# Transformer decoder layer: self-attention, cross-attention and a top-1 expert feed-forward

A Trainium2 kernel in raw Bass, and a series of changes to it. Each change is traced through the code, then its result is given.

The kernel runs in two blocks: `attention` covers self-attention, cross-attention, two layer norms and the router, and `experts` sorts tokens into expert slots, applies the chosen expert and scatters the normalised rows to `out`. Attention is a software pipeline of rounds from -2 to `B`, in which round `i` ends batch `i - 1`, runs the cross-attention scores of batch `i`, projects batch `i + 1` and does the self-attention of batch `i + 2`; rounds 2 to 5 are two trips of a `Fori` with two unrolled rounds each. Two shared PSUM banks, `psX` and `psY`, pass small results from the tensor engine to the vector and scalar engines, ordered by the counters `filled` and `taken`. The cross-attention query and key are split into high and low F32R parts, sent through DRAM to be restacked into `kst` and `qst`, which have two halves each. Most other hand-overs are ordered by a semaphore of their own, whose count grows linearly with the round or tile.

## The inputs

The reference program's inputs, by name, type and shape:

~~~text
x: float32 [8, 256, 128]
ctx_1024: float32 [8, 512, 128]
L0_attn_Wq: float32 [128, 128]
L0_attn_bq: float32 [128]
L0_attn_Wk: float32 [128, 128]
L0_attn_bk: float32 [128]
L0_attn_Wv: float32 [128, 128]
L0_attn_bv: float32 [128]
L0_attn_Wo: float32 [128, 128]
L0_attn_bo: float32 [128]
L0_xattn_Wq: float32 [128, 128]
L0_xattn_bq: float32 [128]
L0_xattn_Wk: float32 [128, 128]
L0_xattn_bk: float32 [128]
L0_xattn_Wv: float32 [128, 128]
L0_xattn_bv: float32 [128]
L0_xattn_Wo: float32 [128, 128]
L0_xattn_bo: float32 [128]
L0_ffn_router_w: float32 [8, 128]
L0_ffn_gate_w: float32 [8, 352, 128]
L0_ffn_up_w: float32 [8, 352, 128]
L0_ffn_down_w: float32 [8, 128, 352]
~~~

## The kernel

This version passes the check below.

~~~python
from contextlib import ExitStack
import concourse.bass as bass
from concourse import mybir
F32 = mybir.dt.float32
F32R = mybir.dt.float32r
I32 = mybir.dt.int32
U32 = mybir.dt.uint32
ALU = mybir.AluOpType
ACT = mybir.ActivationFunctionType
AX = mybir.AxisListType
P = 128
LN_EPS = 1e-5
H, E = 16, 8
G, J = 4, 4
SCALE = 1.0 / float(E) ** 0.5
CEILING = 30.0
CH = 16
END = ("T0", "T1", "aT", "y2", "x2T", "lg")
PROJ = ("k2", "q2", "v2", "nq", "nk")
SELF = ("qk1", "v1", "s1", "p1T", "o1", "y1", "x1T")
SLOTS = {0: (("k2", "Y"),), 1: (("q2", "X"), ("T0", "X"), ("T1", "Y")), 2: (("qk1", "X"),), 3: (("v2", "Y"), ("aT", "X")),
         4: (("v1", "Y"),), 5: (("y2", "X"),), 6: (("s1", "Y"),), 7: (("nq", "X"),), 8: (("p1T", "Y"),), 9: (("nk", "X"),),
         10: (("o1", "Y"),), 11: (("x2T", "X"), ("y1", "Y")), 12: (("lg", "X"),), 14: (("x1T", "Y"),)}
ORDER = tuple(s for n in range(CH) for s in SLOTS.get(n, ()))
BANK = dict(ORDER)
LOOP = (2, 6)
def parts(i, B):
    return (END if 1 <= i <= B else ()) + (PROJ if 0 <= i + 1 < B else ()) + (SELF if 0 <= i + 2 < B else ())
def fill_numbers(B):
    at, count = {}, {"X": 0, "Y": 0}
    for i in range(-2, B + 1):
        for step, bank in ORDER:
            if step in parts(i, B):
                count[bank] += 1
                at[step, i] = count[bank]
    return at
def wait_apart(eng, w, sem, count):
    if not isinstance(count, int):
        count = eng.snap(count)
    eng.wait_ge(w["sem"], w["n"])
    eng.wait_ge(sem, count)
def attention(nc, ctx, w, io):
    B, S, D = io["x"].shape
    SC = io["ctxT"].shape[1] // B
    QT, KT = S // P, SC // P
    x_t = io["x"].rearrange("b (t p) d -> b p t d", p=P)
    at = fill_numbers(B)
    lo, hi = LOOP
    def number(step, i, back=0):
        if isinstance(i, int):
            return at[step, i - back]
        first = at[step, lo - back]
        each = at[step, lo + 1] - at[step, lo]
        return first + each * (i - lo)
    for step, _ in ORDER:
        for back in (0, 1):
            assert all(at[step, n - back] - at[step, lo - back] == (at[step, lo + 1] - at[step, lo]) * (n - lo)
                       for n in range(lo, hi))
    def sb(name, shape, dt=F32):
        return ctx.enter_context(nc.sbuf_tensor(name, shape, dt))
    def sem(name):
        return ctx.enter_context(nc.semaphore(name))
    xTb = sb("xTb", [P, S])
    xrow = sb("xrow", [P, QT, D])
    xb = sb("xb", [P, QT, D])
    qkT1 = sb("qkT1", [P, 2, S])
    v1 = sb("v1", [P, QT, D])
    negmax1 = sb("negmax1", [P, QT])
    shift1 = sb("shift1", [P, QT])
    p1 = sb("p1", [P, QT, S])
    sum1 = sb("sum1", [P, QT])
    rsum1 = sb("rsum1", [P, QT])
    p1T = sb("p1T", [P, QT, S])
    o1T = sb("o1T", [P, S])
    t1 = sb("t1", [P, QT, D])
    st1 = sb("st1", [P, QT, 6])
    mv1 = sb("mv1", [P, QT, 2])
    ve1 = sb("ve1", [P, QT])
    rstd1 = sb("rstd1", [P, QT])
    x1 = sb("x1", [P, QT, D])
    x1b = sb("x1b", [P, B, QT, D])
    x1T = sb("x1T", [P, S])
    ctxb = sb("ctxb", [P, SC])
    qsplit = sb("qsplit", [P, 2, S], F32R)
    ksplit = sb("ksplit", [P, 2, SC], F32R)
    sq = sb("sq", [P, S], F32R)
    sk = sb("sk", [P, SC], F32R)
    kst = sb("kst", [P, 2, G, SC], F32R)
    qrep = sb("qrep", [P, G, S])
    qst = sb("qst", [P, 2, G, J, S], F32R)
    vaug = sb("vaug", [P, 2, KT, H, 32])
    NP2 = 4
    p2 = sb("p2", [P, NP2, J * S])
    oS = sb("oS", [P, G, S])
    rden = sb("rden", [P, QT, H])
    att = sb("att", [P, QT, H, E])
    aT = sb("aT", [P, S])
    t2 = sb("t2", [P, QT, D])
    st2 = sb("st2", [P, QT, 6])
    mv2 = sb("mv2", [P, QT, 2])
    ve2 = sb("ve2", [P, QT])
    rstd2 = sb("rstd2", [P, QT])
    x2s = sb("x2s", [P, QT, D])
    x2T = sb("x2T", [P, S])
    half = sb("half", [P, QT])
    qd = nc.dram_tensor("q_parts", [2, P, S], F32).ap()
    kd = nc.dram_tensor("k_parts", [2, P, SC], F32).ap()
    psS = ctx.enter_context(nc.psum_tensor("psS", [P, 2, J * S], F32))
    psO = ctx.enter_context(nc.psum_tensor("psO", [P, G, S], F32))
    psX = ctx.enter_context(nc.psum_tensor("psX", [P, 512], F32))
    psY = ctx.enter_context(nc.psum_tensor("psY", [P, 512], F32))
    ps = {"X": psX, "Y": psY}
    filled = {"X": sem("X_filled"), "Y": sem("Y_filled")}
    taken = {"X": sem("X_taken"), "Y": sem("Y_taken")}
    xT_in, xrow_in, ctx_in = sem("xT_in"), sem("xrow_in"), sem("ctx_in")
    xb_ready, rstd1_ready, x1b_ready, rstd2_ready, x2_stored = (
        sem(n) for n in ("xb_ready", "rstd1_ready", "x1b_ready", "rstd2_ready", "x2_stored"))
    negmax_ready, shift_ready, rsum_ready = sem("negmax_ready"), sem("shift_ready"), sem("rsum_ready")
    t1_ready, st1_ready, mv1_ready, ve1_ready, x1_ready = (
        sem(n) for n in ("t1_ready", "st1_ready", "mv1_ready", "ve1_ready", "x1_ready"))
    t2_ready, st2_ready, mv2_ready, ve2_ready, x2_ready = (
        sem(n) for n in ("t2_ready", "st2_ready", "mv2_ready", "ve2_ready", "x2_ready"))
    qhigh_ready, khigh_ready, rden_ready = sem("qhigh_ready"), sem("khigh_ready"), sem("rden_ready")
    sq_ready, sk_ready = sem("sq_ready"), sem("sk_ready")
    heads_ready, vaug_cleared = sem("heads_ready"), sem("vaug_cleared")
    kd_in, qd_in, kst_in, qrep_in, qst_ready = (sem(n) for n in ("kd_in", "qd_in", "kst_in", "qrep_in", "qst_ready"))
    scores_done, probs_ready, pv_done, o_taken = (sem(n) for n in ("scores_done", "probs_ready", "pv_done", "o_taken"))
    block = ctx.enter_context(nc.Block())
    def rounds(eng, one):
        for i in range(-2, lo):
            one(i, i % 2, parts(i, B))
        with eng.Fori(0, (hi - lo) // 2) as r:
            for p in range(2):
                one(lo + p + 2 * r, p, parts(lo, B))
        for i in range(hi, B + 1):
            one(i, i % 2, parts(i, B))
    @block.sync
    def _(sp):
        for dst, src in w["loads"]:
            sp.dma_start(dst, src).then_inc(w["sem"], 16)
        def one(i, p, steps):
            later = not isinstance(i, int) or i > -2
            if "qk1" in steps:
                if later:
                    sp.wait_ge(filled["Y"], number("v1", i, 1))
                sp.dma_start(xTb[:], io["xT"][:, bass.ds((i + 2) * S, S)]).then_inc(xT_in, 16)
                if later:
                    sp.wait_ge(xb_ready, i + 2)
                sp.dma_start(xrow[:], x_t[bass.ds(i + 2, 1)].rearrange("b p t d -> p (b t) d")).then_inc(xrow_in, 16)
            if isinstance(i, int) and i == 0:
                sp.wait_ge(w["empty_ready"], 3)
                for dst, src in w["background"]:
                    sp.dma_start(dst, src).then_inc(w["background_in"], 16)
            if "k2" in steps:
                if not isinstance(i, int) or i > -1:
                    sp.wait_ge(filled["Y"], number("v2", i, 1))
                sp.dma_start(ctxb[:], io["ctxT"][:, bass.ds((i + 1) * SC, SC)]).then_inc(ctx_in, 16)
                q = 1 - p
                if not isinstance(i, int) or i >= 0:
                    wait_apart(sp, w, kst_in, 64 * (i + 1))
                    sp.wait_ge(qrep_in, 64 * (i + 1))
                sp.wait_ge(taken["Y"], number("k2", i))
                sp.dma_start(kd.rearrange("c p s -> p c s"), ksplit[:].bitcast(F32)).then_inc(kd_in, 16)
                sp.wait_ge(taken["X"], number("q2", i))
                sp.dma_start(qd.rearrange("c p s -> p c s"), qsplit[:].bitcast(F32)).then_inc(qd_in, 16)
                wait_apart(sp, w, kd_in, 16 * (i + 2))
                if not isinstance(i, int) or i >= 1:
                    sp.wait_ge(scores_done, CH * i)
                for c in range(4):
                    sp.dma_start(kst[32 * c:32 * c + 32, q].bitcast(F32),
                                 kd[c % 2].rearrange("(g r) s -> r g s", g=G)).then_inc(kst_in, 16)
                sp.wait_ge(qd_in, 16 * (i + 2))
                if not isinstance(i, int) or i >= 0:
                    sp.wait_ge(qst_ready, i + 1)
                for c in range(4):
                    sp.dma_start(qrep[32 * c:32 * c + 32],
                                 qd[c // 2].rearrange("(g r) s -> r g s", g=G)).then_inc(qrep_in, 16)
        rounds(sp, one)
    @block.tensor
    def _(pe):
        def mm(out_, l, r, start=True, stop=True, **k):
            return nc.tensor.matmul(out_, l, r, start=start, stop=stop, **k)
        def step(name, i, p):
            bank = ps[BANK[name]]
            fill = number(name, i)
            if not isinstance(fill, int) or fill > 1:
                pe.wait_ge(taken[BANK[name]], fill - 1)
            if name == "qk1":
                pe.wait_ge(xT_in, 16 * (i + 3))
                mm(bank[:, 0:S], w["wqk1"][:, 0], xTb[:])
                last = mm(bank[:, S:2 * S], w["wqk1"][:, 1], xTb[:])
            elif name == "v1":
                for n in range(QT):
                    last = mm(bank[:, n * D:(n + 1) * D], xTb[:, n * P:(n + 1) * P], w["wv1"][:])
            elif name == "s1":
                pe.wait_ge(taken["X"], number("qk1", i))
                for n in range(QT):
                    last = mm(bank[:, n * S:(n + 1) * S], qkT1[:, 0, n * P:(n + 1) * P], qkT1[:, 1, :])
            elif name == "p1T":
                for kt in range(QT):
                    for n in range(QT):
                        last = nc.tensor.transpose(bank[:, kt * S + n * P:kt * S + (n + 1) * P],
                                                   p1[:, n, kt * P:(kt + 1) * P], w["ident"])
            elif name == "o1":
                for kt in range(QT):
                    last = mm(bank[:, 0:S], v1[:, kt, :], p1T[:, kt, :], start=kt == 0, stop=kt == QT - 1)
            elif name == "y1":
                for n in range(QT):
                    last = mm(bank[:, n * D:(n + 1) * D], o1T[:, n * P:(n + 1) * P], w["wo1"][:])
            elif name == "x1T":
                pe.wait_ge(x1_ready, i + 3)
                for n in range(QT):
                    last = nc.tensor.transpose(bank[:, n * P:(n + 1) * P], x1[:, n, :], w["ident"])
            elif name == "q2":
                pe.wait_ge(taken["Y"], number("x1T", i, 1))
                last = mm(bank[:, 0:S], w["wq2"][:], x1T[:])
            elif name == "k2":
                pe.wait_ge(ctx_in, 16 * (i + 2))
                last = mm(bank[:], w["wk2"][:], ctxb[:])
            elif name == "v2":
                for n in range(KT):
                    last = mm(bank[:, n * D:(n + 1) * D], ctxb[:, n * P:(n + 1) * P], w["wv2"][:])
            elif name == "nq":
                pe.wait_ge(sq_ready, i + 2)
                last = mm(bank[:, 0:S], w["heads"][:], sq[:])
            elif name == "nk":
                pe.wait_ge(sk_ready, i + 2)
                last = mm(bank[:], w["heads"][:], sk[:])
            elif name in ("T0", "T1"):
                n = int(name == "T1")
                pe.wait_ge(o_taken, 2 * i)
                for g in range(G):
                    last = nc.tensor.transpose(bank[:, g * P:(g + 1) * P], oS[:, g, n * P:(n + 1) * P], w["ident"])
            elif name == "aT":
                pe.wait_ge(taken["Y"], number("T1", i))
                for n in range(QT):
                    last = nc.tensor.transpose(bank[:, n * P:(n + 1) * P], att[:, n].rearrange("p h e -> p (h e)"), w["ident"])
            elif name == "y2":
                pe.wait_ge(taken["X"], number("aT", i))
                for n in range(QT):
                    last = mm(bank[:, n * D:(n + 1) * D], aT[:, n * P:(n + 1) * P], w["wo2"][:])
            elif name == "x2T":
                pe.wait_ge(x2_ready, i)
                for n in range(QT):
                    last = nc.tensor.transpose(bank[:, n * P:(n + 1) * P], x2s[:, n, :], w["ident"])
            else:
                pe.wait_ge(taken["X"], number("x2T", i))
                for n in range(QT):
                    last = mm(bank[:, 8 * n:8 * n + 8], x2T[:, n * P:(n + 1) * P], w["router"][:])
            last.then_inc(filled[BANK[name]], 1)
        def scores(i, p, c):
            g, kt = c // KT, c % KT
            if c == 0:
                pe.wait_ge(kst_in, 64 * (i + 1))
                pe.wait_ge(qst_ready, i + 1)
            if c >= 2 or not isinstance(i, int) or i > 0:
                pe.wait_ge(probs_ready, CH * i + c - 1)
            for jj in range(J // 2):
                last = mm(psS[:, c % 2, jj * 2 * S:(jj + 1) * 2 * S], kst[:, p, g, kt * P:(kt + 1) * P],
                          qst[:, p, g, 2 * jj:2 * jj + 2, :])
            last.then_inc(scores_done, 1)
        def times_v(i, p, c):
            g, kt = c // KT, c % KT
            if c % 8 == 0 and (not isinstance(i, int) or i > 0):
                pe.wait_ge(o_taken, 2 * i - 1 + c // 8)
            pe.wait_ge(probs_ready, CH * i + c + 1)
            for j in range(J):
                last = mm(psO[32 * j:32 * j + 32, g, :], vaug[:, p, kt, G * g + j, :], p2[:, c % NP2, j * S:(j + 1) * S],
                          start=kt == 0, stop=kt == KT - 1, tile_position=(0, 32 * j), skip_group_check=True)
            last.then_inc(pv_done, 1)
        def one(i, p, steps):
            cross = not isinstance(i, int) or 0 <= i < B
            for c in range(CH):
                if cross and c + 1 < CH:
                    scores(i, p, c + 1)
                if cross and c == CH - 1 and "k2" in steps:
                    scores(i + 1, 1 - p, 0)
                for name, _ in SLOTS.get(c, ()):
                    if name in steps:
                        step(name, i, p)
                if cross:
                    times_v(i, p, c)
            if isinstance(i, int) and i == -1:
                scores(0, 0, 0)
        pe.wait_ge(w["sem"], w["n"])
        pe.wait_ge(heads_ready, 1)
        pe.wait_ge(vaug_cleared, 2)
        rounds(pe, one)
    @block.scalar
    def _(act):
        def one(i, p, steps):
            cross = not isinstance(i, int) or 0 <= i < B
            for c in range(CH):
                if cross:
                    act.wait_ge(scores_done, CH * i + c + 1)
                    if c >= NP2 or not isinstance(i, int) or i > 0:
                        act.wait_ge(pv_done, CH * i + c + 1 - NP2)
                    nc.scalar.activation(p2[:, c % NP2, :], psS[:, c % 2, :], ACT.Exp, scale=SCALE,
                                         bias=-CEILING).then_inc(probs_ready, 1)
                if c == 3 and "qk1" in steps:
                    act.wait_ge(filled["X"], number("qk1", i))
                    nc.scalar.activation(qkT1[:, 0, :], psX[:, 0:S], ACT.Identity, bias=w["bcol"][:, 0:1])
                    nc.scalar.activation(qkT1[:, 1, :], psX[:, S:2 * S], ACT.Identity,
                                         bias=w["bcol"][:, 1:2]).then_inc(taken["X"], 1)
                if c == 7 and "s1" in steps:
                    act.wait_ge(shift_ready, i + 3)
                    for n in range(QT):
                        last = nc.scalar.activation(p1[:, n, :], psY[:, n * S:(n + 1) * S], ACT.Exp, scale=SCALE,
                                                    bias=shift1[:, n:n + 1], accum_out=sum1[:, n:n + 1])
                    last.then_inc(taken["Y"], 1)
        act.wait_ge(w["sem"], w["n"])
        rounds(act, one)
    @block.vector
    def _(dve):
        V = nc.vector
        def read(name, i):
            dve.wait_ge(filled[BANK[name]], number(name, i))
            return ps[BANK[name]]
        def took(name, ins):
            ins.then_inc(taken[BANK[name]], 1)
        def split(name, i, dst, n, bias, high_ready):
            bank = read(name, i)
            V.tensor_scalar(dst[:, 0, :], bank[:, 0:n], bias, None, ALU.add).then_inc(high_ready, 1)
            dve.wait_ge(high_ready, i + 2)
            took(name, V.scalar_tensor_tensor(dst[:, 1, :], bank[:, 0:n], bias, dst[:, 0, :].bitcast(F32),
                                              ALU.add, ALU.subtract))
        def statistics(src, src_ready, st, st_ready, mv, mv_ready, ve, ve_ready, count):
            dve.wait_ge(src_ready, count)
            for n in range(QT):
                last = V.bn_stats(st[:, n, :], src[:, n, :])
            last.then_inc(st_ready, 1)
            wait_apart(dve, w, st_ready, count)
            for n in range(QT):
                last = V.bn_aggr(mv[:, n, :], st[:, n, :])
            last.then_inc(mv_ready, 1)
            dve.wait_ge(mv_ready, count)
            V.tensor_scalar(ve[:], mv[:, :, 1], LN_EPS, None, ALU.add).then_inc(ve_ready, 1)
        def outputs(half, count):
            dve.wait_ge(pv_done, count)
            V.tensor_copy(oS[:, 2 * half:2 * half + 2], psO[:, 2 * half:2 * half + 2]).then_inc(o_taken, 1)
        def step(name, i, p):
            if name == "k2":
                if not isinstance(i, int) or i >= 0:
                    dve.wait_ge(kd_in, 16 * (i + 1))
                    dve.wait_ge(sk_ready, i + 1)
                split("k2", i, ksplit, SC, w["bcol"][:, 3:4], khigh_ready)
            elif name == "q2":
                if not isinstance(i, int) or i >= 0:
                    dve.wait_ge(qd_in, 16 * (i + 1))
                    dve.wait_ge(sq_ready, i + 1)
                split("q2", i, qsplit, S, w["bcol"][:, 2:3], qhigh_ready)
            elif name in ("T0", "T1"):
                n = int(name == "T1")
                T = read(name, i)[:].rearrange("p (h c) -> p h c", c=32)
                V.reciprocal(rden[:, n, :], T[:, :, E]).then_inc(rden_ready, 1)
                dve.wait_ge(rden_ready, 2 * i - 1 + n)
                took(name, V.tensor_tensor(att[:, n], T[:, :, 0:E], rden[:, n, :].unsqueeze(2).broadcast_to([P, H, E]), ALU.mult))
            elif name == "v2":
                if not isinstance(i, int) or i > 0:
                    dve.wait_ge(pv_done, CH * i)
                bank = read(name, i)
                took(name, V.tensor_tensor(vaug[:, 1 - p, :, :, 0:E], bank[:].rearrange("p (t h e) -> p t h e", t=KT, h=H),
                                           w["bv2"][:].rearrange("p (h e) -> p h e", h=H).unsqueeze(1).broadcast_to([P, KT, H, E]),
                                           ALU.add))
            elif name == "aT":
                took(name, V.tensor_copy(aT[:], read(name, i)[:, 0:S]))
            elif name == "v1":
                took(name, V.tensor_tensor(v1[:], read(name, i)[:, 0:QT * D].rearrange("p (t d) -> p t d", t=QT),
                                           w["bv1"][:].unsqueeze(1).broadcast_to([P, QT, D]), ALU.add))
            elif name == "y2":
                bank = read(name, i)
                dve.wait_ge(x1b_ready, i)
                V.tensor_tensor(t2[:], bank[:, 0:QT * D].rearrange("p (t d) -> p t d", t=QT), x1b_of(i - 1), ALU.add).then_inc(t2_ready, 1)
                dve.wait_ge(t2_ready, i)
                dve.sem_inc(taken[BANK[name]], 1)
                statistics(t2, t2_ready, st2, st2_ready, mv2, mv2_ready, ve2, ve2_ready, i)
            elif name == "s1":
                bank = read(name, i)
                V.tensor_reduce(negmax1[:], bank[:].rearrange("p (t k) -> p t k", t=QT), AX.X, ALU.max,
                                negate=True).then_inc(negmax_ready, 1)
                dve.wait_ge(negmax_ready, i + 3)
                V.tensor_scalar(shift1[:], negmax1[:], SCALE, None, ALU.mult).then_inc(shift_ready, 1)
            elif name == "nq":
                took(name, V.tensor_reduce(w["qnorm"][:, bass.ds(i + 1, 1)], read(name, i)[:, 0:S], AX.X, ALU.max))
            elif name == "nk":
                took(name, V.tensor_reduce(w["knorm"][:, bass.ds(i + 1, 1)], read(name, i)[:], AX.X, ALU.max))
            elif name == "p1T":
                bank = read(name, i)
                V.reciprocal(rsum1[:], sum1[:]).then_inc(rsum_ready, 1)
                took(name, V.tensor_copy(p1T[:].rearrange("p t d -> p (t d)"), bank[:]))
            elif name == "o1":
                took(name, V.tensor_copy(o1T[:], read(name, i)[:, 0:S]))
            elif name == "x2T":
                took(name, V.tensor_copy(x2T[:], read(name, i)[:, 0:S]))
            elif name == "y1":
                bank = read(name, i)
                dve.wait_ge(xb_ready, i + 3)
                dve.wait_ge(rsum_ready, i + 3)
                for n in range(QT):
                    last = V.scalar_tensor_tensor(t1[:, n, :], bank[:, n * D:(n + 1) * D], rsum1[:, n:n + 1], xb[:, n, :],
                                                  ALU.mult, ALU.add)
                last.then_inc(t1_ready, 1)
                dve.wait_ge(t1_ready, i + 3)
                dve.sem_inc(taken[BANK[name]], 1)
                statistics(t1, t1_ready, st1, st1_ready, mv1, mv1_ready, ve1, ve1_ready, i + 3)
            elif name == "lg":
                took(name, V.tensor_copy(w["logits"][:, bass.ds(QT * (i - 1), QT), :],
                                         read(name, i)[:, 0:8 * QT].rearrange("p (t e) -> p t e", t=QT)))
            elif name == "x1T":
                dve.wait_ge(rstd1_ready, i + 3)
                if not isinstance(i, int) or i > -2:
                    dve.wait_ge(x1b_ready, i + 2)
                for n in range(QT):
                    last = V.tensor_scalar(x1[:, n, :], t1[:, n, :], mv1[:, n, 0:1], rstd1[:, n:n + 1], ALU.subtract, ALU.mult)
                last.then_inc(x1_ready, 1)
                took(name, V.tensor_copy(x1T[:], read(name, i)[:, 0:S]))
        def x1b_of(b):
            return x1b[:, bass.ds(b, 1)].rearrange("p b t d -> p (b t) d")
        def one(i, p, steps):
            cross = not isinstance(i, int) or 0 <= i < B
            if not isinstance(i, int) or i >= 1:
                outputs(1, CH * i)
            for c in range(CH):
                for name, _ in SLOTS.get(c, ()):
                    if name in steps and name != "qk1":
                        step(name, i, p)
                if c == 6 and "y2" in steps:
                    dve.wait_ge(rstd2_ready, i)
                    if not isinstance(i, int) or i >= 2:
                        dve.wait_ge(x2_stored, i - 1)
                    for n in range(QT):
                        last = V.tensor_scalar(x2s[:, n, :], t2[:, n, :], mv2[:, n, 0:1], rstd2[:, n:n + 1], ALU.subtract, ALU.mult)
                    last.then_inc(x2_ready, 1)
                if c == 9 and cross:
                    outputs(0, CH * i + 8)
        dve.wait_ge(w["sem"], w["n"])
        V.tensor_copy(w["heads"][:], w["same_head"]).then_inc(heads_ready, 1)
        rounds(dve, one)
    @block.gpsimd
    def _(pool):
        Q = nc.gpsimd
        def one(i, p, steps):
            if "qk1" in steps:
                pool.wait_ge(xrow_in, 16 * (i + 3))
                if not isinstance(i, int) or i > -2:
                    pool.wait_ge(t1_ready, i + 2)
                Q.tensor_tensor(xb[:], xrow[:], w["bo1"][:].unsqueeze(1).broadcast_to([P, QT, D]), ALU.add).then_inc(xb_ready, 1)
            if "k2" in steps:
                if not isinstance(i, int) or i >= 0:
                    pool.wait_ge(filled["X"], number("nk", i, 1))
                pool.wait_ge(khigh_ready, i + 2)
                Q.tensor_tensor(sk[:], ksplit[:, 0, :].bitcast(F32), ksplit[:, 0, :].bitcast(F32), ALU.mult).then_inc(sk_ready, 1)
                pool.wait_ge(qhigh_ready, i + 2)
                Q.tensor_tensor(sq[:], qsplit[:, 0, :].bitcast(F32), qsplit[:, 0, :].bitcast(F32), ALU.mult).then_inc(sq_ready, 1)
            if "y2" in steps:
                pool.wait_ge(ve2_ready, i)
                Q.tensor_tensor(rstd2[:], ve2[:], half[:], ALU.pow).then_inc(rstd2_ready, 1)
            if "k2" in steps:
                pool.wait_ge(qrep_in, 64 * (i + 2))
                if not isinstance(i, int) or i >= 1:
                    wait_apart(pool, w, scores_done, CH * i)
                for j in range(J):
                    last = Q.tensor_scalar(qst[:, 1 - p, :, j, :], qrep[:], w["place"][:, j:j + 1], 1.0, ALU.mult, ALU.mult)
                last.then_inc(qst_ready, 1)
            if "y2" in steps:
                pool.wait_ge(x2_ready, i)
                Q.tensor_copy(w["x2"][:, bass.ds(QT * (i - 1), QT), 0:D], x2s[:]).then_inc(x2_stored, 1)
            if "qk1" in steps:
                pool.wait_ge(ve1_ready, i + 3)
                Q.tensor_tensor(rstd1[:], ve1[:], half[:], ALU.pow).then_inc(rstd1_ready, 1)
                pool.wait_ge(x1_ready, i + 3)
                Q.tensor_tensor(x1b_of(i + 2), x1[:], w["bo2"][:].unsqueeze(1).broadcast_to([P, QT, D]), ALU.add).then_inc(x1b_ready, 1)
        def x1b_of(b):
            return x1b[:, bass.ds(b, 1)].rearrange("p b t d -> p (b t) d")
        Q.memset(vaug[:, :, :, :, E:32], 0.0).then_inc(vaug_cleared, 1)
        pool.wait_ge(vaug_cleared, 1)
        Q.memset(vaug[:, :, :, :, E:E + 1], 1.0).then_inc(vaug_cleared, 1)
        Q.memset(half[:], -0.5)
        Q.memset(w["empty"][:, 0:D], 0.0).then_inc(w["empty_ready"], 1)
        Q.memset(w["empty"][:, D:D + 4].bitcast(I32), B * S).then_inc(w["empty_ready"], 1)
        Q.iota(w["x2"][:, :, D:D + 4].bitcast(I32), [[P, B * QT], [0, 4]], base=0, channel_multiplier=1).then_inc(w["empty_ready"], 1)
        pool.wait_ge(w["sem"], w["n"])
        rounds(pool, one)
        pool.wait_ge(x2_stored, B)
def experts(nc, ctx, w, io):
    out = io["out"].rearrange("b s d -> (b s) d")
    NTOK, D = out.shape
    NT, NE, F = NTOK // P, w["logits"].shape[2], w["gu"].shape[2] // 2
    NS = w["slots"].shape[0] // P
    FC = w["down"].shape[2]
    tail = F - (FC - 1) * P
    def sb(name, shape, dt=F32):
        return ctx.enter_context(nc.sbuf_tensor(name, shape, dt))
    def sem(name):
        return ctx.enter_context(nc.semaphore(name))
    top = sb("top", [P, NT])
    is_top = sb("is_top", [P, NT, NE])
    rank = sb("rank", [P, NT, NE])
    first = sb("first", [P, NT])
    chosen = sb("chosen", [P, NT, NE])
    total = sb("total", [P, NE, NT])
    upto = sb("upto", [P, NE, NT])
    before = sb("before", [P, NE, NT])
    over = sb("over", [P, NE, NT])
    tiles = sb("tiles", [P, NE])
    ends = sb("ends", [P, NE])
    base = sb("base", [P, NE])
    local = sb("local", [P, NT, NE])
    place = sb("slot_all", [P, NT, NE])
    mine = sb("slot_mine", [P, NT, NE])
    slot_f = sb("slot_f", [P, NT])
    slot = sb("slot", [P, NT], U32)
    past = sb("past", [P, NS, NE])
    expert_f = sb("expert_f", [P, NS])
    expert = sb("expert", [P, NS], I32)
    xs = sb("xs", [P, 2, D + 4])
    xsT = sb("xsT", [P, 2, P])
    silu = sb("silu", [P, 2, F])
    hid = sb("hid", [P, 2, FC * P])
    hidT = sb("hidT", [P, 2, FC, P])
    t3 = sb("t3", [P, 2, D])
    st3 = sb("st3", [P, 2, 6])
    mv3 = sb("mv3", [P, 2, 2])
    ve3 = sb("ve3", [P, 2])
    rstd3 = sb("rstd3", [P, 2])
    y3 = sb("y3", [P, 2, D])
    half3 = sb("half3", [P, 1])
    psX = ctx.enter_context(nc.psum_tensor("psXs", [P, 512], F32))
    psG = ctx.enter_context(nc.psum_tensor("psG", [P, 2, 512], F32))
    psU = ctx.enter_context(nc.psum_tensor("psU", [P, 2, 512], F32))
    psH = ctx.enter_context(nc.psum_tensor("psH", [P, 512], F32))
    psY = ctx.enter_context(nc.psum_tensor("psYs", [P, 2, 512], F32))
    routed, chosen_ready, counted = sem("routed"), sem("chosen_ready"), sem("counted")
    slot_ready, expert_ready, scattered = sem("slot_ready"), sem("expert_ready"), sem("scattered")
    xs_in = [sem("even_tile_in"), sem("odd_tile_in")]
    xT_done, xT_taken, gu_done, silu_ready = (sem(n) for n in ("xs_turned", "xsT_ready", "gu_done", "silu_ready"))
    hid_ready, hT_done, hT_taken, y_done, t3_ready = (sem(n) for n in ("hid_ready", "hid_turned", "hidT_ready", "y_done", "t3_ready"))
    st3_ready, mv3_ready, ve3_ready, rstd3_ready, y3_ready = (
        sem(n) for n in ("st3_ready", "mv3_ready", "ve3_ready", "rstd3_ready", "y3_ready"))
    stored = [sem("even_stored"), sem("odd_stored")]
    hid_cleared, half_set = sem("hid_cleared"), sem("half_set")
    c = w["route_consts"]
    block = ctx.enter_context(nc.Block())
    tile_rows = w["slots"].rearrange("(s p) c -> s p c", p=P)
    def pairs(eng, one, n, lead):
        loops = (n - lead - 2) // 2
        for s in range(lead):
            one(s, s % 2, s // 2)
        with eng.Fori(0, loops) as r:
            for k in range(2):
                one(lead + k + 2 * r, k, lead // 2 + r)
        for s in range(lead + 2 * loops, n):
            one(s, s % 2, s // 2)
    def at_least(eng, s, low, sem_, count):
        if not isinstance(s, int) or s >= low:
            eng.wait_ge(sem_, count)
    @block.vector
    def _(dve):
        V = nc.vector
        steps = [0]
        def link(ins):
            steps[0] += 1
            ins.then_inc(routed, 1)
            dve.wait_ge(routed, steps[0])
        def by_expert(a):
            return a.unsqueeze(1).broadcast_to([P, NT, NE])
        V.memset(hid[:], 0.0).then_inc(hid_cleared, 1)
        link(V.tensor_reduce(top[:], w["logits"][:], AX.X, ALU.max))
        link(V.tensor_tensor(is_top[:], w["logits"][:], top[:].unsqueeze(2).broadcast_to([P, NT, NE]), ALU.is_equal))
        link(V.tensor_tensor(rank[:], is_top[:], by_expert(c["rank"]), ALU.mult))
        link(V.tensor_reduce(first[:], rank[:], AX.X, ALU.max))
        V.tensor_tensor(chosen[:], rank[:], first[:].unsqueeze(2).broadcast_to([P, NT, NE]), ALU.is_equal).then_inc(chosen_ready, 1)
        dve.wait_ge(counted, 1)
        link(V.tensor_copy(total[:], psU[:, 0, 0:NT * NE].rearrange("p (t e) -> p e t", t=NT)))
        flat = lambda a: a.rearrange("p e t -> p (e t)")
        link(V.tensor_tensor_scan(flat(upto[:]), c["within"], flat(total[:]), 0.0, ALU.mult, ALU.add))
        link(V.tensor_tensor(before[:], upto[:], total[:], ALU.subtract))
        link(V.tensor_tensor(over[:], upto[:, :, NT - 1:NT].broadcast_to([P, NE, NT]),
                             c["steps"].unsqueeze(1).broadcast_to([P, NE, NT]), ALU.is_gt))
        link(V.tensor_reduce(tiles[:], over[:], AX.X, ALU.add))
        link(V.tensor_tensor_scan(ends[:], c["ones8"], tiles[:], 0.0, ALU.mult, ALU.add))
        link(V.tensor_tensor(base[:], ends[:], tiles[:], ALU.subtract))
        link(V.tensor_tensor(local[:], psG[:, 0, 0:NT * NE].rearrange("p (t e) -> p t e", t=NT),
                             before[:].rearrange("p e t -> p t e"), ALU.add))
        link(V.scalar_tensor_tensor(place[:], by_expert(base[:]), float(P), local[:], ALU.mult, ALU.add))
        link(V.tensor_tensor(mine[:], place[:], chosen[:], ALU.mult))
        link(V.tensor_reduce(slot_f[:], mine[:], AX.X, ALU.add))
        V.tensor_copy(slot[:], slot_f[:]).then_inc(slot_ready, 1)
        link(V.tensor_tensor(past[:], ends[:].unsqueeze(1).broadcast_to([P, NS, NE]),
                             c["tile"].unsqueeze(2).broadcast_to([P, NS, NE]), ALU.is_le))
        link(V.tensor_reduce(expert_f[:], past[:], AX.X, ALU.add))
        V.tensor_scalar(expert[:], expert_f[:], float(NE - 1), None, ALU.min).then_inc(expert_ready, 1)
        def one(s, p, h):
            dve.wait_ge(silu_ready, s + 1)
            at_least(dve, s, 2, hT_done, s - 1)
            V.tensor_tensor(hid[:, p, 0:F], silu[:, p, :], psU[:, p, 0:F], ALU.mult).then_inc(hid_ready, 1)
            if not isinstance(s, int) or s >= 1:
                finish(s - 1, 1 - p, h - 1 + p)
        def finish(s, p, h):
            dve.wait_ge(y_done, s + 1)
            V.tensor_tensor(t3[:, p], psY[:, p, 0:D], xs[:, p, 0:D], ALU.add).then_inc(t3_ready, 1)
            dve.wait_ge(t3_ready, s + 1)
            V.bn_stats(st3[:, p], t3[:, p]).then_inc(st3_ready, 1)
            wait_apart(dve, w, st3_ready, s + 1)
            V.bn_aggr(mv3[:, p], st3[:, p]).then_inc(mv3_ready, 1)
            dve.wait_ge(mv3_ready, s + 1)
            V.tensor_scalar(ve3[:, p:p + 1], mv3[:, p, 1:2], LN_EPS, None, ALU.add).then_inc(ve3_ready, 1)
            dve.wait_ge(rstd3_ready, s + 1)
            at_least(dve, s, 2, stored[p], 16 * h)
            V.tensor_scalar(y3[:, p], t3[:, p], mv3[:, p, 0:1], rstd3[:, p:p + 1], ALU.subtract, ALU.mult).then_inc(y3_ready, 1)
        pairs(dve, one, NS, 2)
        finish(NS - 1, (NS - 1) % 2, (NS - 1) // 2)
    @block.tensor
    def _(pe):
        def mm(out_, l, r, start=True, stop=True):
            return nc.tensor.matmul(out_, l, r, start=start, stop=stop)
        pe.wait_ge(chosen_ready, 1)
        one_hot = chosen[:].rearrange("p t e -> p (t e)")
        mm(psG[:, 0, 0:NT * NE], c["earlier"], one_hot)
        mm(psU[:, 0, 0:NT * NE], c["ones"], one_hot).then_inc(counted, 1)
        pe.wait_ge(expert_ready, 1)
        pe.wait_ge(w["background_in"], 16 * len(w["background"]))
        def turn(s, p, h):
            pe.wait_ge(xs_in[p], 16 * (h + 1))
            at_least(pe, s, 1, xT_taken, s)
            nc.tensor.transpose(psX[:, 0:P], xs[:, p, 0:D], w["ident"]).then_inc(xT_done, 1)
        def down(s, p, e):
            for n in range(FC):
                k = P if n < FC - 1 else tail
                last = mm(psY[:, p, 0:D], hidT[0:k, p, n, :], w["down"][0:k, bass.ds(e, 1), n, :].rearrange("k e n -> k (e n)"),
                          start=n == 0, stop=n == FC - 1)
            last.then_inc(y_done, 1)
        def one(s, p, h):
            e = pe.value_load(expert[0:1, bass.ds(s, 1)], min_val=0, max_val=NE - 1)
            pe.wait_ge(xT_taken, s + 1)
            at_least(pe, s, 2, hid_ready, s - 1)
            for n, bank in ((0, psG), (1, psU)):
                last = mm(bank[:, p, 0:F], xsT[:, p, :], w["gu"][:, bass.ds(e, 1), n * F:(n + 1) * F].rearrange("k e n -> k (e n)"))
            last.then_inc(gu_done, 1)
            if not isinstance(s, int) or s + 1 < NS:
                turn(s + 1, 1 - p, h + p)
            pe.wait_ge(hid_ready, s + 1)
            at_least(pe, s, 1, hT_taken, s)
            if isinstance(s, int) and s == 0:
                pe.wait_ge(hid_cleared, 1)
            for n in range(FC):
                last = nc.tensor.transpose(psH[:, n * P:(n + 1) * P], hid[:, p, n * P:(n + 1) * P], w["ident"])
            last.then_inc(hT_done, 1)
            pe.wait_ge(hT_taken, s + 1)
            at_least(pe, s, 2, t3_ready, s - 1)
            down(s, p, e)
        turn(0, 0, 0)
        pairs(pe, one, NS, 2)
    @block.scalar
    def _(act):
        def one(s, p, h):
            act.wait_ge(xT_done, s + 1)
            at_least(act, s, 2, gu_done, s - 1)
            nc.scalar.activation(xsT[:, p, :], psX[:, 0:P], ACT.Identity).then_inc(xT_taken, 1)
            act.wait_ge(gu_done, s + 1)
            at_least(act, s, 2, hid_ready, s - 1)
            nc.scalar.activation(silu[:, p, :], psG[:, p, 0:F], ACT.Silu).then_inc(silu_ready, 1)
            act.wait_ge(hT_done, s + 1)
            at_least(act, s, 2, y_done, s - 1)
            nc.scalar.activation(hidT[:, p].rearrange("p n t -> p (n t)"), psH[:, 0:FC * P], ACT.Identity).then_inc(hT_taken, 1)
        pairs(act, one, NS, 2)
    @block.sync
    def _(sp):
        def one(s, p, h):
            at_least(sp, s, 2, stored[p], 16 * h)
            sp.dma_start(xs[:, p], tile_rows[bass.ds(s, 1)].rearrange("s p c -> p (s c)")).then_inc(xs_in[p], 16)
        sp.wait_ge(scattered, 16 * NT)
        pairs(sp, one, NS, 2)
    @block.gpsimd
    def _(pool):
        nc.gpsimd.memset(half3[:], -0.5).then_inc(half_set, 1)
        pool.wait_ge(half_set, 1)
        pool.wait_ge(slot_ready, 1)
        pool.wait_ge(w["background_in"], 16 * len(w["background"]))
        for t in range(NT):
            nc.gpsimd.indirect_dma_start(out=w["slots"], out_offset=bass.IndirectOffsetOnAxis(ap=slot[:, t:t + 1], axis=0),
                                         in_=w["x2"][:, t, :], in_offset=None).then_inc(scattered, 16)
        def one(s, p, h):
            pool.wait_ge(ve3_ready, s + 1)
            nc.gpsimd.tensor_tensor(rstd3[:, p:p + 1], ve3[:, p:p + 1], half3[:], ALU.pow).then_inc(rstd3_ready, 1)
            wait_apart(pool, w, y3_ready, s + 1)
            nc.gpsimd.indirect_dma_start(out=out, out_offset=bass.IndirectOffsetOnAxis(ap=xs[:, p, D:D + 1].bitcast(U32), axis=0),
                                         in_=y3[:, p, :], in_offset=None, bounds_check=NTOK - 1,
                                         oob_is_err=False).then_inc(stored[p], 16)
        pairs(pool, one, NS, 2)
        for p in range(2):
            pool.wait_ge(stored[p], 16 * ((NS + 1 - p) // 2))
def decoder_layer(nc, x, xT, ctxT, Wq1, bq1, Wk1, bk1, Wv1, bv1, Wo1, bo1, Wq2, bq2, Wk2, bk2, Wv2, bv2, Wo2, bo2,
                  routerT, gate_up, down, shape_consts, out):
    B, S, D = x.shape
    NT = B * S // P
    NE, F = down.shape[0], down.shape[1]
    NS = NT + NE - 1
    io = {"x": x, "xT": xT, "ctxT": ctxT, "out": out}
    with ExitStack() as whole:
        def sb(name, shape, dt=F32):
            return whole.enter_context(nc.sbuf_tensor(name, shape, dt))
        w = {"wqk1": sb("wqk1", [P, 2, D]), "bcol": sb("bcol", [P, 4]), "heads": sb("heads", [P, P], F32R),
             "shape_consts": sb("shape_consts_sb", [P, shape_consts.shape[1]]), "router": sb("router", [P, NE])}
        for n in ("wv1", "wo1", "wq2", "wk2", "wv2", "wo2", "bv1", "bv2", "bo1", "bo2"):
            w[n] = sb(n + "_sb", [P, D])
        cs = w["shape_consts"]
        at = [0]
        def const(n):
            at[0] += n
            return cs[:, at[0] - n:at[0]]
        w["ident"], w["same_head"], w["place"] = const(P), const(P), const(J)
        w["route_consts"] = {"earlier": const(P), "ones": const(P), "within": const(NE * NT), "rank": const(NE),
                             "ones8": const(NE), "steps": const(NT), "tile": const(NS)}
        assert at[0] == shape_consts.shape[1]
        w["qnorm"], w["knorm"] = sb("qnorm", [P, B]), sb("knorm", [P, B])
        w["logits"] = sb("logits", [P, NT, NE])
        w["x2"] = sb("x2", [P, NT, D + 4])
        w["empty"] = sb("empty", [P, D + 4])
        w["gu"] = sb("gu", [P, NE, 2 * F])
        w["down"] = sb("down_sb", [P, NE, -(-F // P), D])
        w["slots"] = nc.dram_tensor("slots", [NS * P, D + 4], F32).ap()
        loads = [(w["wqk1"][:, 0], Wq1), (w["wqk1"][:, 1], Wk1), (cs[:], shape_consts)]
        loads += [(w["bcol"][:, n:n + 1], b.rearrange("(p a) -> p a", a=1)) for n, b in enumerate((bq1, bk1, bq2, bk2))]
        loads += [(w[n][:], a) for n, a in (("wv1", Wv1), ("wo1", Wo1), ("wq2", Wq2), ("wk2", Wk2), ("wv2", Wv2), ("wo2", Wo2))]
        loads += [(w[n][:], b.rearrange("(a p) -> a p", a=1).broadcast_to([P, D]))
                  for n, b in (("bv1", bv1), ("bv2", bv2), ("bo1", bo1), ("bo2", bo2))]
        loads += [(w["router"][:], routerT)]
        w["loads"], w["n"] = loads, 16 * len(loads)
        whole_tiles = F // P * P
        w["background"] = [(w["gu"][:], gate_up)]
        w["background"] += [(w["down"][:, :, n, :], down[:, n * P:(n + 1) * P, :].rearrange("e k n -> k e n")) for n in range(F // P)]
        w["background"] += [(w["down"][0:F - whole_tiles, :, F // P, :], down[:, whole_tiles:, :].rearrange("e k n -> k e n")),
                            (w["slots"].rearrange("(s p) c -> p s c", p=P), w["empty"][:].unsqueeze(1).broadcast_to([P, NS, D + 4]))]
        w["sem"] = whole.enter_context(nc.semaphore("weights_in"))
        w["background_in"] = whole.enter_context(nc.semaphore("background_in"))
        w["empty_ready"] = whole.enter_context(nc.semaphore("empty_ready"))
        with ExitStack() as ctx:
            attention(nc, ctx, w, io)
        with ExitStack() as ctx:
            experts(nc, ctx, w, io)
def _laid_out(x, ctx_1024, **inputs):
    import numpy as np
    plain = np.ascontiguousarray
    B, S, D = x.shape
    NE, F, _ = inputs["L0_ffn_gate_w"].shape
    NT = B * S // P
    out = {"x": plain(x), "xT": plain(x.reshape(B * S, D).T), "ctxT": plain(ctx_1024.reshape(-1, D).T)}
    for layer, tag in (("attn", "1"), ("xattn", "2")):
        for n in ("q", "k", "v", "o"):
            out["W" + n + tag] = plain(inputs[f"L0_{layer}_W{n}"])
            out["b" + n + tag] = plain(inputs[f"L0_{layer}_b{n}"])
    out["routerT"] = plain(inputs["L0_ffn_router_w"].T)
    gate_up = np.concatenate([inputs["L0_ffn_gate_w"], inputs["L0_ffn_up_w"]], axis=1)
    out["gate_up"] = plain(gate_up.transpose(2, 0, 1))
    out["down"] = plain(inputs["L0_ffn_down_w"].transpose(0, 2, 1))
    p = np.arange(P)
    parts_ = [
        np.eye(P),
        p[:, None] // E == p[None, :] // E,
        p[:, None] % 32 // E == np.arange(J)[None, :],
        p[:, None] < p[None, :],
        np.ones((P, P)),
        np.tile(np.arange(NE * NT) % NT != 0, (P, 1)),
        np.tile(np.arange(NE, 0, -1), (P, 1)),
        np.ones((P, NE)),
        np.tile(np.arange(NT) * P, (P, 1)),
        np.tile(np.arange(NT + NE - 1), (P, 1)),
    ]
    out["shape_consts"] = np.concatenate([a.astype(np.float32) for a in parts_], axis=1)
    return out
def kernel(**inputs):
    import numpy as np
    import concourse.bacc as bacc
    from concourse.bass_utils import run_bass_kernel_spmd
    nc = bacc.Bacc("TRN2", target_bir_lowering=False, num_devices=1)
    arrays = _laid_out(**{k: np.asarray(v) for k, v in inputs.items()})
    args = {n: nc.dram_tensor(n, a.shape, mybir.dt.from_np(a.dtype), kind="ExternalInput").ap() for n, a in arrays.items()}
    shape = inputs["x"].shape
    out = nc.dram_tensor("out", shape, F32, kind="ExternalOutput").ap()
    decoder_layer(nc, out=out, **args)
    r = run_bass_kernel_spmd(nc, [arrays], core_ids=[0])
    return r.results[0]["out"]
~~~

## The check

Each version is built for the chip and then run in the instruction-level simulator with its race detector on. The run must end, and the outputs must be finite and agree with the reference within bounds. A version can fail by a data race (a PSUM bank conflict among them), a semaphore race, a deadlock, NaN or inf, wrong values, a read of memory that it has not written, or a refusal by the build. The simulator fills memory that was never written with NaN and refuses most reads of bytes that still belong to an earlier tile.

## Change 1, to the kernel above

~~~diff
--- before.py
+++ after.py
@@ -163,7 +163,7 @@
                 sp.dma_start(kd.rearrange("c p s -> p c s"), ksplit[:].bitcast(F32)).then_inc(kd_in, 16)
                 sp.wait_ge(taken["X"], number("q2", i))
                 sp.dma_start(qd.rearrange("c p s -> p c s"), qsplit[:].bitcast(F32)).then_inc(qd_in, 16)
-                wait_apart(sp, w, kd_in, 16 * (i + 2))
+                sp.wait_ge(kd_in, 16 * (i + 2))
                 if not isinstance(i, int) or i >= 1:
                     sp.wait_ge(scores_done, CH * i)
                 for c in range(4):
@@ -329,7 +329,7 @@
             for n in range(QT):
                 last = V.bn_stats(st[:, n, :], src[:, n, :])
             last.then_inc(st_ready, 1)
-            wait_apart(dve, w, st_ready, count)
+            dve.wait_ge(st_ready, count)
             for n in range(QT):
                 last = V.bn_aggr(mv[:, n, :], st[:, n, :])
             last.then_inc(mv_ready, 1)
~~~

The change replaces `wait_apart` with a plain `wait_ge` for `kd_in` on the sync queue and for `st_ready` in `statistics`. Two things are to be checked: whether the wait on `kd_in` and its neighbours can be built with counts held in registers inside `Fori`, and whether each `bn_aggr` starts only after the `bn_stats` writes it reads from `st` have completed.

The sync queue writes `kd` once per round from round -1 to `B - 2`, each time with `then_inc(kd_in, 16)`, so round `i` waits for `16 * (i + 2)`: 64 to 112 for rounds 2 to 5. Inside `Fori` this count and the next one, in `sp.wait_ge(scores_done, CH * i)`, are register expressions. Some lines above, the same queue already places `sp.wait_ge(qrep_in, 64 * (i + 1))` directly before `sp.wait_ge(taken["Y"], number("k2", i))`. The new pair has the form of that pair, so it can be built.

In `statistics` the `bn_stats` instructions write `st`, and the last of them carries `then_inc(st_ready, 1)`. The increment fires when that instruction completes, and VectorE's queue is strict FIFO, so it covers every `n`. One increment per call meets `count`, which is `i + 3` for `st1` from round -2 and `i` for `st2` from round 1. The dropped wait on `weights_in` was already met at the head of the queue. Each `bn_aggr` reads finished statistics.

Verdict: it passes the check.

Result: the version passed the check.

## Change 2, to the kernel above

~~~diff
--- before.py
+++ after.py
@@ -156,16 +156,19 @@
                     sp.wait_ge(filled["Y"], number("v2", i, 1))
                 sp.dma_start(ctxb[:], io["ctxT"][:, bass.ds((i + 1) * SC, SC)]).then_inc(ctx_in, 16)
                 q = 1 - p
+                k2_taken, q2_taken, loaded, kd_count, scored = (
+                    n if isinstance(n, int) else sp.snap(n)
+                    for n in (number("k2", i), number("q2", i), 64 * (i + 1), 16 * (i + 2), CH * i))
                 if not isinstance(i, int) or i >= 0:
-                    wait_apart(sp, w, kst_in, 64 * (i + 1))
-                    sp.wait_ge(qrep_in, 64 * (i + 1))
-                sp.wait_ge(taken["Y"], number("k2", i))
+                    sp.wait_ge(kst_in, loaded)
+                    sp.wait_ge(qrep_in, loaded)
+                sp.wait_ge(taken["Y"], k2_taken)
                 sp.dma_start(kd.rearrange("c p s -> p c s"), ksplit[:].bitcast(F32)).then_inc(kd_in, 16)
-                sp.wait_ge(taken["X"], number("q2", i))
+                sp.wait_ge(taken["X"], q2_taken)
                 sp.dma_start(qd.rearrange("c p s -> p c s"), qsplit[:].bitcast(F32)).then_inc(qd_in, 16)
-                wait_apart(sp, w, kd_in, 16 * (i + 2))
+                sp.wait_ge(kd_in, kd_count)
                 if not isinstance(i, int) or i >= 1:
-                    sp.wait_ge(scores_done, CH * i)
+                    sp.wait_ge(scores_done, scored)
                 for c in range(4):
                     sp.dma_start(kst[32 * c:32 * c + 32, q].bitcast(F32),
                                  kd[c % 2].rearrange("(g r) s -> r g s", g=G)).then_inc(kst_in, 16)
~~~

The change computes five wait counts of the sync queue's k2 section first, snapping those that depend on the loop register, and replaces its two `wait_apart` calls with `wait_ge`. Two things are to be checked: whether the snapped counts of both unrolled rounds fit the sync engine's registers, and whether each wait on `kst_in`, `kd_in` and `scores_done` receives the count of its own round.

Inside `Fori`, `k2_taken`, `q2_taken`, `loaded`, `kd_count` and `scored` are expressions on `r`, and each passes through `sp.snap(n)`. Their last uses are the waits on `taken["Y"]`, `taken["X"]`, `qrep_in`, `kd_in` and `scores_done`, all in the same k2 section. The round with `p = 1` computes its own five only after these. Five snapped values are live at the peak beside the loop counter, and `bacc.Bacc` allocates registers, so the second round can take what the first has released.

The snaps stand in the loop body and are taken anew on each trip. In the order of the names, round 2 gets 32, 19, 192, 64 and 32; round 3 gets 41, 28, 256, 80 and 48. Four `kst` loads add 64 per round from round -1, so `64 * (i + 1)` covers all earlier loads. One `kd` write adds 16, giving `16 * (i + 2)`. `CH * i` means that batch `i - 1`, the last reader of `kst[:, q]`, has finished its scores. Each wait holds the count of its own round.

Verdict: it passes the check.

Result: the version passed the check.

## Change 3, on top of change 2

~~~diff
--- before.py
+++ after.py
@@ -461,9 +461,10 @@
             if "k2" in steps:
                 pool.wait_ge(qrep_in, 64 * (i + 2))
                 if not isinstance(i, int) or i >= 1:
-                    wait_apart(pool, w, scores_done, CH * i)
+                    pool.wait_ge(scores_done, CH * i)
                 for j in range(J):
-                    last = Q.tensor_scalar(qst[:, 1 - p, :, j, :], qrep[:], w["place"][:, j:j + 1], 1.0, ALU.mult, ALU.mult)
+                    last = Q.tensor_tensor(qst[:, 1 - p, :, j, :], qrep[:], w["place"][:, j:j + 1].unsqueeze(1).broadcast_to([P, G, S]),
+                                           ALU.mult)
                 last.then_inc(qst_ready, 1)
             if "y2" in steps:
                 pool.wait_ge(x2_ready, i)
~~~

The change waits on `scores_done` without `wait_apart` and builds `qst` with a `tensor_tensor` multiply by a broadcast `place` column instead of a `tensor_scalar`. Two things are to be checked: whether the pool's waits on `qrep_in` and `scores_done` can be built with counts held in registers, and whether the broadcast multiply writes the same F32R values over all of `[P, G, S]`.

In a looped round the pool meets `pool.wait_ge(qrep_in, 64 * (i + 2))` and then `pool.wait_ge(scores_done, CH * i)`, both with register expressions. The same queue already has `pool.wait_ge(filled["X"], number("nk", i, 1))` directly before `pool.wait_ge(khigh_ready, i + 2)`, so this form can be built. The counts are right too: four `qrep` loads give 64 per round from round -1, and 16 scores per batch make `CH * i` the end of batch `i - 1`, the last reader of `qst[:, 1 - p]`.

`qst[:, 1 - p, :, j, :]` and `qrep[:]` both have shape `[P, G, S]`. The column `w["place"][:, j:j + 1]` is `[P, 1]`; `unsqueeze(1)` and `broadcast_to([P, G, S])` repeat it along both free dimensions, as the operand `w["bo1"]` is repeated along one on this engine. Its values are 0 or 1, and the former second factor was 1.0, so every fp32 product is the same. The output tile is still F32R, a type that `Q.tensor_tensor(sk[:], ...)` also writes from F32 inputs. All `J` slices receive the same values as before.

Verdict: it passes the check.

Result: the version passed the check.

## Change 4, on top of change 1

~~~diff
--- before.py
+++ after.py
@@ -34,11 +34,8 @@
                 count[bank] += 1
                 at[step, i] = count[bank]
     return at
-def wait_apart(eng, w, sem, count):
-    if not isinstance(count, int):
-        count = eng.snap(count)
+def apart(eng, w):
     eng.wait_ge(w["sem"], w["n"])
-    eng.wait_ge(sem, count)
 def attention(nc, ctx, w, io):
     B, S, D = io["x"].shape
     SC = io["ctxT"].shape[1] // B
@@ -157,13 +154,15 @@
                 sp.dma_start(ctxb[:], io["ctxT"][:, bass.ds((i + 1) * SC, SC)]).then_inc(ctx_in, 16)
                 q = 1 - p
                 if not isinstance(i, int) or i >= 0:
-                    wait_apart(sp, w, kst_in, 64 * (i + 1))
+                    sp.wait_ge(kst_in, 64 * (i + 1))
+                    apart(sp, w)
                     sp.wait_ge(qrep_in, 64 * (i + 1))
                 sp.wait_ge(taken["Y"], number("k2", i))
                 sp.dma_start(kd.rearrange("c p s -> p c s"), ksplit[:].bitcast(F32)).then_inc(kd_in, 16)
                 sp.wait_ge(taken["X"], number("q2", i))
                 sp.dma_start(qd.rearrange("c p s -> p c s"), qsplit[:].bitcast(F32)).then_inc(qd_in, 16)
                 sp.wait_ge(kd_in, 16 * (i + 2))
+                apart(sp, w)
                 if not isinstance(i, int) or i >= 1:
                     sp.wait_ge(scores_done, CH * i)
                 for c in range(4):
@@ -330,6 +329,7 @@
                 last = V.bn_stats(st[:, n, :], src[:, n, :])
             last.then_inc(st_ready, 1)
             dve.wait_ge(st_ready, count)
+            apart(dve, w)
             for n in range(QT):
                 last = V.bn_aggr(mv[:, n, :], st[:, n, :])
             last.then_inc(mv_ready, 1)
@@ -458,7 +458,8 @@
             if "k2" in steps:
                 pool.wait_ge(qrep_in, 64 * (i + 2))
                 if not isinstance(i, int) or i >= 1:
-                    wait_apart(pool, w, scores_done, CH * i)
+                    pool.wait_ge(scores_done, CH * i)
+                    apart(pool, w)
                 for j in range(J):
                     last = Q.tensor_scalar(qst[:, 1 - p, :, j, :], qrep[:], w["place"][:, j:j + 1], 1.0, ALU.mult, ALU.mult)
                 last.then_inc(qst_ready, 1)
@@ -601,7 +602,8 @@
             V.tensor_tensor(t3[:, p], psY[:, p, 0:D], xs[:, p, 0:D], ALU.add).then_inc(t3_ready, 1)
             dve.wait_ge(t3_ready, s + 1)
             V.bn_stats(st3[:, p], t3[:, p]).then_inc(st3_ready, 1)
-            wait_apart(dve, w, st3_ready, s + 1)
+            dve.wait_ge(st3_ready, s + 1)
+            apart(dve, w)
             V.bn_aggr(mv3[:, p], st3[:, p]).then_inc(mv3_ready, 1)
             dve.wait_ge(mv3_ready, s + 1)
             V.tensor_scalar(ve3[:, p:p + 1], mv3[:, p, 1:2], LN_EPS, None, ALU.add).then_inc(ve3_ready, 1)
@@ -683,7 +685,8 @@
         def one(s, p, h):
             pool.wait_ge(ve3_ready, s + 1)
             nc.gpsimd.tensor_tensor(rstd3[:, p:p + 1], ve3[:, p:p + 1], half3[:], ALU.pow).then_inc(rstd3_ready, 1)
-            wait_apart(pool, w, y3_ready, s + 1)
+            pool.wait_ge(y3_ready, s + 1)
+            apart(pool, w)
             nc.gpsimd.indirect_dma_start(out=out, out_offset=bass.IndirectOffsetOnAxis(ap=xs[:, p, D:D + 1].bitcast(U32), axis=0),
                                          in_=y3[:, p, :], in_offset=None, bounds_check=NTOK - 1,
                                          oob_is_err=False).then_inc(stored[p], 16)
~~~

The change replaces `wait_apart` with a helper `apart`, so that each wait on the real semaphore comes first, without an explicit snap, and the wait on `weights_in` follows it. Two things are to be checked: whether the waits on `kst_in` and `kd_in` can be built with register-held counts in their new positions, and whether the pool's wait on `scores_done` still protects `qst` from early overwriting.

The sync queue now has `sp.wait_ge(kst_in, 64 * (i + 1))`, a wait on `weights_in` for the constant `w["n"]`, then `sp.wait_ge(qrep_in, 64 * (i + 1))`. The first and third use the same register expression, and the third stood unsnapped in the version this starts from. `sp.wait_ge(kd_in, 16 * (i + 2))` is likewise parted from `scores_done` by the constant wait. The 18 loads that raise `weights_in` to 288 are issued at the head of this queue, so the constant waits pass. Both waits can be built, and reversing two waits that must both hold changes no order.

On the pool, `pool.wait_ge(scores_done, CH * i)` still precedes the four multiplies into `qst[:, 1 - p]`. That half last held batch `i - 1`. The last matmul of each of its 16 score steps raises `scores_done`, and matmuls complete in program order, so `CH * i` covers all its reads: 16 in round 1, 32 in round 2. Rounds -1 and 0 fill halves 0 and 1 for the first time. No multiply starts early.

Verdict: it passes the check.

Result: the version passed the check.

## Change 5, on top of change 4

~~~diff
--- before.py
+++ after.py
@@ -34,8 +34,6 @@
                 count[bank] += 1
                 at[step, i] = count[bank]
     return at
-def apart(eng, w):
-    eng.wait_ge(w["sem"], w["n"])
 def attention(nc, ctx, w, io):
     B, S, D = io["x"].shape
     SC = io["ctxT"].shape[1] // B
@@ -155,14 +153,12 @@
                 q = 1 - p
                 if not isinstance(i, int) or i >= 0:
                     sp.wait_ge(kst_in, 64 * (i + 1))
-                    apart(sp, w)
                     sp.wait_ge(qrep_in, 64 * (i + 1))
                 sp.wait_ge(taken["Y"], number("k2", i))
                 sp.dma_start(kd.rearrange("c p s -> p c s"), ksplit[:].bitcast(F32)).then_inc(kd_in, 16)
                 sp.wait_ge(taken["X"], number("q2", i))
                 sp.dma_start(qd.rearrange("c p s -> p c s"), qsplit[:].bitcast(F32)).then_inc(qd_in, 16)
                 sp.wait_ge(kd_in, 16 * (i + 2))
-                apart(sp, w)
                 if not isinstance(i, int) or i >= 1:
                     sp.wait_ge(scores_done, CH * i)
                 for c in range(4):
@@ -329,7 +325,6 @@
                 last = V.bn_stats(st[:, n, :], src[:, n, :])
             last.then_inc(st_ready, 1)
             dve.wait_ge(st_ready, count)
-            apart(dve, w)
             for n in range(QT):
                 last = V.bn_aggr(mv[:, n, :], st[:, n, :])
             last.then_inc(mv_ready, 1)
@@ -459,7 +454,6 @@
                 pool.wait_ge(qrep_in, 64 * (i + 2))
                 if not isinstance(i, int) or i >= 1:
                     pool.wait_ge(scores_done, CH * i)
-                    apart(pool, w)
                 for j in range(J):
                     last = Q.tensor_scalar(qst[:, 1 - p, :, j, :], qrep[:], w["place"][:, j:j + 1], 1.0, ALU.mult, ALU.mult)
                 last.then_inc(qst_ready, 1)
@@ -539,7 +533,7 @@
     st3_ready, mv3_ready, ve3_ready, rstd3_ready, y3_ready = (
         sem(n) for n in ("st3_ready", "mv3_ready", "ve3_ready", "rstd3_ready", "y3_ready"))
     stored = [sem("even_stored"), sem("odd_stored")]
-    hid_cleared, half_set = sem("hid_cleared"), sem("half_set")
+    hid_cleared = sem("hid_cleared")
     c = w["route_consts"]
     block = ctx.enter_context(nc.Block())
     tile_rows = w["slots"].rearrange("(s p) c -> s p c", p=P)
@@ -603,7 +597,6 @@
             dve.wait_ge(t3_ready, s + 1)
             V.bn_stats(st3[:, p], t3[:, p]).then_inc(st3_ready, 1)
             dve.wait_ge(st3_ready, s + 1)
-            apart(dve, w)
             V.bn_aggr(mv3[:, p], st3[:, p]).then_inc(mv3_ready, 1)
             dve.wait_ge(mv3_ready, s + 1)
             V.tensor_scalar(ve3[:, p:p + 1], mv3[:, p, 1:2], LN_EPS, None, ALU.add).then_inc(ve3_ready, 1)
@@ -675,8 +668,7 @@
         pairs(sp, one, NS, 2)
     @block.gpsimd
     def _(pool):
-        nc.gpsimd.memset(half3[:], -0.5).then_inc(half_set, 1)
-        pool.wait_ge(half_set, 1)
+        nc.gpsimd.memset(half3[:], -0.5)
         pool.wait_ge(slot_ready, 1)
         pool.wait_ge(w["background_in"], 16 * len(w["background"]))
         for t in range(NT):
@@ -686,7 +678,6 @@
             pool.wait_ge(ve3_ready, s + 1)
             nc.gpsimd.tensor_tensor(rstd3[:, p:p + 1], ve3[:, p:p + 1], half3[:], ALU.pow).then_inc(rstd3_ready, 1)
             pool.wait_ge(y3_ready, s + 1)
-            apart(pool, w)
             nc.gpsimd.indirect_dma_start(out=out, out_offset=bass.IndirectOffsetOnAxis(ap=xs[:, p, D:D + 1].bitcast(U32), axis=0),
                                          in_=y3[:, p, :], in_offset=None, bounds_check=NTOK - 1,
                                          oob_is_err=False).then_inc(stored[p], 16)
~~~

The change deletes `apart` and all its calls, and removes `half_set` with the wait that followed the memset of `half3`. Two things are to be checked: whether the adjacent waits on `kst_in` and `qrep_in`, and on `kd_in` and `scores_done`, can be built with register-held counts, and whether the memset of `half3` is complete before the first `pow` reads it.

`sp.wait_ge(kst_in, 64 * (i + 1))` now stands directly before the wait on `qrep_in`, and `kd_in` before `scores_done`. The queue already sets `qrep_in` directly before `taken["Y"]` with register counts, and no threshold changes. These waits hold.

`nc.gpsimd.memset(half3[:], -0.5)` now carries no increment. The pool then waits on `slot_ready` and `background_in`, issues the scatters that raise `scattered`, waits for `ve3_ready` to reach 1, and starts the `pow` that reads `half3`. `ve3_ready` is raised by VectorE; its chain leads back through `t3`, `xs` and the sync load to `scattered`, which DMA engines raise when rows of `w["x2"]` land. None of these events reports the memset.

By the Trainium skill, "GPSIMD Engine Reference", a Pool instruction's completion gates what waits on its semaphore and does not hold back the next Pool instruction. Only queue order stands between this write and this read, so the detector finds a data race on `half3`. Each Q7 core reads only partitions it wrote itself, so the stale read that the page describes, between different cores, does not arise here.

Verdict: it fails with a data race.

Result: the version failed with a data race.

~~~text
RaceCondition: Single-core race (core 0)
READ(half3) without proper synchronization with prior op WRITE(half3) which is Pool instruction #100, but this READ is only synchronized with Pool instructions through #99.
Prior Instruction I-3711 :  PL Memset out=[dt.float32@half3_set:[[1, 128], [1, 1]]] mode=Const constant=3204448256 
Current Instruction I-3763 :  PL TensorTensor wait:S[ve3_ready]>=1 out=[dt.float32@rstd3_set:[[2, 128], [1, 1]]] in=[dt.float32@ve3_set:[[2, 128], [1, 1]], dt.float32@half3_set:[[1, 128], [1, 1]]] op=AluOpType.pow  update:S[rstd3_ready]++1
~~~

## Change 6, to the kernel above

~~~diff
--- before.py
+++ after.py
@@ -458,9 +458,10 @@
             if "k2" in steps:
                 pool.wait_ge(qrep_in, 64 * (i + 2))
                 if not isinstance(i, int) or i >= 1:
-                    wait_apart(pool, w, scores_done, CH * i)
+                    pool.wait_ge(scores_done, CH * i)
                 for j in range(J):
-                    last = Q.tensor_scalar(qst[:, 1 - p, :, j, :], qrep[:], w["place"][:, j:j + 1], 1.0, ALU.mult, ALU.mult)
+                    last = Q.tensor_tensor(qst[:, 1 - p, :, j, :], qrep[:], w["place"][:, j:j + 1].unsqueeze(1).broadcast_to([P, G, S]),
+                                           ALU.mult)
                 last.then_inc(qst_ready, 1)
             if "y2" in steps:
                 pool.wait_ge(x2_ready, i)
~~~

The change waits on `scores_done` with a plain `wait_ge` and forms `qst` by a `tensor_tensor` multiply with a broadcast column of `place`. Two things are to be checked: whether the broadcast operand gives `tensor_tensor` the shape and F32R result that `scores` needs, and whether the waits on `qrep_in` and `scores_done` can be built together with register-held counts.

`w["place"][:, j:j + 1]` is `[P, 1]`; `unsqueeze(1)` makes it `[P, 1, 1]` and `broadcast_to` makes it `[P, G, S]`, the shape of `qrep[:]` and of `qst[:, 1 - p, :, j, :]`. The engine already takes such an operand in the `xb` addition, with `w["bo1"][:].unsqueeze(1)`. The column is 0 or 1 and marks, in each block of 32 rows, those of head `j` of the group, and the factor 1.0 that disappears changed nothing, so the fp32 products stay. `qst` is declared F32R like `kst`, and `Q.tensor_tensor(sk[:], ...)` also writes F32R from F32. `scores` therefore gets two F32R operands with the same values.

In a looped round `pool.wait_ge(qrep_in, 64 * (i + 2))` is followed by `pool.wait_ge(scores_done, CH * i)`. The pool already has `filled["X"]` directly before `khigh_ready`, both with register counts, so the pair can be built. In round 2 the thresholds are 256, four rounds of four 16-increment loads, and 32, the scores of batches 0 and 1. So `qrep` has landed and the old half of `qst` is free.

Verdict: it passes the check.

Result: the version passed the check.
